# A change to a kernel

A Trainium2 kernel in raw Bass. Each change is traced through the code before it is run; then its result is given, and at the end why.

## The inputs

From the reference program:

~~~python
kernel_name = 'mk_vit_tower_d2_tok_img1024_r4_e839d7'
~~~

The reference program's inputs, by name, type and shape:

~~~text
x: float32 [16, 3, 96, 96]
L0_tok_ln1_w: float32 [768]
L0_tok_ln1_b: float32 [768]
L0_tok_lin_w: float32 [768, 256]
L0_tok_lin_b: float32 [256]
L0_tok_ln2_w: float32 [256]
L0_tok_ln2_b: float32 [256]
L0_tok_pos_embedding: float32 [1, 37, 256]
L0_tok_cls_token: float32 [1, 1, 256]
L0_attn_Wq: float32 [256, 256]
L0_attn_bq: float32 [256]
L0_attn_Wkv: float32 [32, 256]
L0_attn_bkv: float32 [32]
L0_attn_Wo: float32 [256, 256]
L0_attn_bo: float32 [256]
L0_ffn_gate_w: float32 [256, 8]
L0_ffn_gate_bias: float32 [8]
L0_ffn_w_gate: float32 [8, 256, 128]
L0_ffn_w_up: float32 [8, 256, 128]
L0_ffn_w_down: float32 [8, 128, 256]
L0_ffn_sw_gate: float32 [256, 256]
L0_ffn_sw_up: float32 [256, 256]
L0_ffn_sw_down: float32 [256, 256]
L1_attn_Wq: float32 [256, 256]
L1_attn_bq: float32 [256]
L1_attn_Wk: float32 [256, 256]
L1_attn_Wv: float32 [256, 256]
L1_attn_bv: float32 [256]
L1_attn_Wo: float32 [256, 256]
L1_attn_bo: float32 [256]
L1_attn_lna_w: float32 [256]
L1_attn_lnc_w: float32 [16]
L1_attn_lnd_w: float32 [16]
L1_attn_Wlq: float32 [16, 16]
L1_attn_blq: float32 [16]
L1_attn_Wlk: float32 [16, 16]
L1_attn_blk: float32 [16]
L1_attn_Wlv: float32 [16, 16]
L1_attn_blv: float32 [16]
L1_attn_temp: float32 []
L1_attn_threshold: float32 []
L1_attn_factor: float32 []
L1_ffn_w_gate: float32 [768, 256]
L1_ffn_w_up: float32 [768, 256]
L1_ffn_w_down: float32 [256, 768]
~~~

## The kernel

This version passes the check below. Parts that the changes do not touch are left out, as marked.

~~~python
from contextlib import ExitStack
import concourse.bass as bass
from concourse import mybir
F32 = mybir.dt.float32
ALU = mybir.AluOpType
ACT = mybir.ActivationFunctionType
AX = mybir.AxisListType
P = 128
B = 16
NG = 6
T = NG * NG + 1
PS = 16
NC = 3
D = 256
KD = D // P
HD = 16
NH = 8
NT = B * T
TT = 5
LAST = NT - (TT - 1) * P
NP = TT * P
CB = B // 2
CH = CB * T
KW = NH * T
G3 = 3 * T
QROWS = 4 * 2 * NH * T + 48
RT = 5
SLOTS = CB + 1
R = 2 * NH * T
NE = 8
EI = 128
NX = NE + 2
FI = 768
FC = FI // P
FN = FC * NT
UC = [(c, min(c + 512, FN)) for c in range(0, FN, 512)]
PARTS = [(c, min(c + 1024, FN)) for c in range(0, FN, 1024)]
SIG_STEPS = 65536.0
I32, U16 = mybir.dt.int32, mybir.dt.uint16
BLK = 32
NB = D // BLK
EPS = 1e-5
SM = HD ** -0.5
MAGIC = 1.5 * 2.0 ** 23
QA = 32767.0
QWT = 7.0
TINY = 1e-12
HP = NT // 2
TF = 2 * NH
CF = B * TF
DEQUANTISE = [()] + [tuple((k // 5, k % 5) for k in range(5 * e // 3, 5 * (e + 1) // 3)) for e in range(9)] + [()]
KSCALE = HD ** -0.25
POOL_HEADS = (2, 5, 5)
N_CONSTS = 1
N_COLS = 3 + 4 + 3
N_SMALL_W = 3 + 3 + 1
N_ATTN_W = 6 + 1 + 1
PK = 2 * NC
PV = NC * PS * PS
DA = D + 1 + NG
POOL_WINDOWS = 4
DVE_CHUNKS = 4
TR = T + 2
def fills():
    def channel(c):
        f.extend((("xp", 2 * c + half, g), "act") for g in range(2) for half in range(2))
    f = [(("ad", t), "act") for t in range(TT)]
    f.append((("ln",), "act"))
    channel(0)
    f.append((("cs",), "act"))
# ... lines 71 to 78 stand in the diff
    f.append((("wn",), "dve"))
    f.append((("bl",), "dve"))
    f.append((("bq",), "act"))
    f.extend((("wT", n), "act") for n in ("q0", "o0"))
    f.append((("wkvT",), "act"))
    f.extend((("pw", n), "act") for n in range(2))
    for i in range(3):
        f.append((("xT", 0, i), "act"))
    f.append((("k0",), "dve"))
    for g in range(6):
        f.append((("q0", g), "act" if g % 2 else "dve"))
    for u in range(2):
        f.extend((("S", u, j), "dve") for j in range(4))
        if not u:
            f.append((("v0",), "dve"))
    for u in range(2):
        f.extend((("PT", u, t), "act" if u == 0 or t % 2 == 0 else "dve") for t in range(RT))
        if u:
            f.append((("wo", 0, 0), "dve"))
        f.extend((("PV", u, g), "act") for g in range(2))
    f.extend((("wo", 0, j), "dve") for j in range(1, 3))
    f.extend((("wc", n), "act") for n in ("q", 1, 2, 3))
    for i in range(3):
        f.append((("xT", 1, i), "act"))
    f.extend((("lg", c), "act") for c in range(2))
    f.append((("lgT",), "act"))
    for e in range(NX + 1):
        if e < NX:
            for c in range(2):
                f.append((("g", e, c), "act"))
                f.append((("u", e, c), "dve"))
        if 1 <= e <= NE or e == NX:
            for i in range(3):
                f.append((("d", min(e - 1, NE), i), "dve"))
    f.extend((("fw", n), "dve" if n % 2 else "act") for n in range(6))
    f.extend((("wT", n), "act") for n in ("v1", "o1"))
    f.append((("cst",), "act"))
    for i in range(3):
        f.append((("xT", 2, i), "dve" if i == 1 else "act"))
    us = range(2)
    f.extend((("nc", "k", 1, u), "act") for u in us)
    for u in us:
        f.append((("nc", "q", 1, u), "dve"))
        f.append((("nv", 1, u), "act"))
    f.extend((("nc", "k", 2, u), "act") for u in us)
    f.extend((("vt", u), "act") for u in us)
    for a in (1, 2, 3):
        f.append((("fS", a, 0), "dve"))
        f.append((("fV", a), "act"))
        f.append((("fS", a, 1), "dve"))
        if a == 1:
            f.extend((("vr", 0, j), "dve") for j in range(4))
            f.extend((("vr", 1, j), "act" if j < 2 else "dve") for j in range(4))
        else:
            f.extend((("out", a - 1, u), "act") for u in us)
        f.extend((("fPT", a, u), "act") for u in us)
        if a == 1:
            f.extend((("nv", 2, u), "act") for u in us)
        if a == 1:
            f.append((("nc", "k", 3, 0), "act"))
        if a == 3:
            f.append((("df",), "dve"))
        f.extend((("O", a, u), "dve") for u in us)
        if a == 1:
            f.append((("nc", "k", 3, 1), "act"))
        f.extend((("OT", a, u), "dve") for u in us)
        if a < 3:
            f.extend((("nc", "q", a + 1, u), "dve") for u in us)
        if a == 1:
            f.extend((("nv", 3, u), "act") for u in us)
    f.extend((("out", 3, u), "dve") for u in us)
    for i in range(3):
        f.append((("wo", 1, i), "dve"))
    f.extend((("fw", n), "act") for n in range(6, 9))
    for i in range(3):
        f.append((("xT", 3, i), "dve" if i == 1 else "act"))
    f.extend((("ga", o, c), "act") for o in range(FC) for c in range(2))
    f.append((("mx", 1), "dve"))
    f.extend((("up", c), "act") for c in range(len(UC)))
    f.extend((("mx", n), "dve") for n in (2, 3, 4))
    f.extend((("dn", t), "dve") for t in range(TT))
    return f
FILLS = fills()
FILL = {key: n for n, (key, _) in enumerate(FILLS)}
assert len(FILL) == len(FILLS)
NTH = {}
for _who in ("act", "dve", "rates"):
    for _n, _key in enumerate(k for k, w in FILLS if w == _who):
# ... lines 167 to 171 left out
def build(nc, i, out):
    with ExitStack() as ctx:
# ... lines 174 to 180 left out
        BIG = XI + PK * NT + 3 * KD * NE * EI
# ... lines 182 to 191 left out
        patT = cut(big, PK * NT).rearrange("p (k t) -> p k t", k=PK)
        patT_bt = patT.rearrange("p k (b t) -> p k b t", t=T)
# ... lines 194 to 202 left out
        assert at[0] <= XI + PK * NT
# ... lines 204 to 217 left out
        assert PK * D == FC * D and 2 * VX + FC * D >= at[0] - 2 * FC * D
        lin_w = fraw[2].rearrange("p (k n) -> p k n", k=PK)
# ... lines 220 to 348 left out
        image_of_ready = sem("image_of_ready")
# ... lines 350 to 352 left out
        weights_centred = sem("weights_centred")
        weights_centred_pool = sem("weights_centred_pool")
# ... lines 355 to 393 left out
        def filled(eng, key):
            eng.wait_ge(bank_filled, FILL[key] + 1)
        def emptied(eng, key):
            who, nth = NTH[key]
            eng.wait_ge(emptied_by[who], nth)
        def bank_of(key):
            return banks[FILL[key] % 8]
        def take(eng, key):
            filled(eng, key)
            return bank_of(key)
# ... lines 404 to 409 left out
        def _(sp):
# ... lines 411 to 413 left out
            for c in range(NC):
                sp.dma_start(imv[0:96, c, :], im[c]).then_inc(images_in[c], 16)
                if c == 0:
                    for n in range(NC):
                        sp.dma_start(lin_w[:, 2 * n:2 * n + 2, :], lw[n]).then_inc(patch_w_in, 16)
# ... lines 419 to 462 left out
        def _(pool):
# ... lines 464 to 498 left out
            pool.tensor_copy(image_of[:, 0:NT].rearrange("p (b t) -> p b t", t=T)[:, :, 1:T].rearrange("p b (g w) -> p b g w", g=NG),
                             ident[0:96, 0:96].rearrange("p (b g) -> p b g", b=B).unsqueeze(3).to_broadcast([96, B, NG, NG])
                             ).then_inc(image_of_ready, 1)
# ... lines 502 to 509 left out
            for k in range(DVE_CHUNKS, PK):
                v = lin_w[:, k, :]
                link(pool.tensor_scalar(v, v, ln_cols[:, k // 2, 0, k % 2:k % 2 + 1], 1.0, ALU.mult, ALU.mult))
                pool.tensor_tensor(v, v, mean_row, ALU.subtract).then_inc(weights_centred_pool, 1)
# ... lines 514 to 571 left out
        def _(act):
# ... lines 573 to 599 left out
            def channel(c):
                for g in range(2):
                    for k in (2 * c, 2 * c + 1):
                        b = take(act, ("xp", k, g))
# ... lines 604 to 863 left out
        def _(dve):
# ... lines 865 to 923 left out
            def centred_weights(k):
                dve.scalar_tensor_tensor(out=lin_w[:, k, :], in0=lin_w[:, k, :], scalar=ln_cols[:, k // 2, 0, k % 2:k % 2 + 1],
                                         in1=mean_row, op0=ALU.mult, op1=ALU.subtract).then_inc(weights_centred, 1)
# ... lines 927 to 930 left out
            for k in range(DVE_CHUNKS):
# ... lines 932 to 960 left out
            def embedded(j):
                n, ts = (P if j < 2 else LAST), tiles_of(j)
                for t in ts:
                    key = ("y", t if j == 0 else 2 * j)
                    b = take(dve, key)
                    ins = dve.scalar_tensor_tensor(out=h[0:n, t, :], in0=b[0:n, (t - key[1]) * D:(t - key[1] + 1) * D],
# ... lines 967 to 969 left out
                emptied(dve, key)
# ... lines 971 to 1223 left out
            def keys_normed(u):
                dve.wait_ge(keys_rooted, u + 1)
                b = bank_of(("nc", "k", 1, u))
# ... lines 1227 to 1370 left out
            maximum(1, 2 * FC)
            link(scale_from(1, scale(0)))
            for lo, hi in PARTS:
                if hi > (FC - 1) * NT:
                    emptied(dve, ("ga", FC - 1, 1))
                dve.tensor_scalar(gate_int[:, lo:hi], gate[:, lo:hi], qs[:, 1, 1:2], None, ALU.mult).then_inc(gate_on_grid, 1)
            link(dve.tensor_scalar(qs[:, 5, 0:1], scale(1), 1.0 / SIG_STEPS, None, ALU.mult))
            unit_over_range(3, qs[:, 5, 0:1])
            up_maximum(0)
            def gated(n):
                lo, hi = PARTS[n]
                dve.wait_ge(sig_done, n + 1)
                return dve.tensor_tensor(sig[:, lo:hi], sig_int[:, lo:hi], gate_int[:, lo:hi], ALU.mult)
            def part_of(buf, n):
                lo, hi = PARTS[n]
                return buf[:, lo:hi]
            made = mark(gated(0))
            up_maximum(1)
            after(made)
            part_maximum(0, part_of(sig, 0))
            up_maximum(2)
            made = mark(gated(1))
            up_maximum(3)
            after(made)
            part_maximum(1, part_of(sig, 1))
            made = mark(gated(2))
            up_maximum(4)
            after(made)
            part_maximum(2, part_of(sig, 2))
            made = mark(gated(3))
            up_maximum(5)
            link(up_maximum(6))
            dve.tensor_reduce(mx[:, 2:3], up_part[:, 0:len(UC)], AX.X, ALU.max).then_inc(mx_ready, 1)
            after(made)
            link(part_maximum(3, part_of(sig, 3)))
            maximum(3, len(PARTS))
            scale_from(2, scale(0)).then_inc(up_scaled, 1)
            dve.wait_ge(up_scaled, 1)
            scale_from(3, qs[:, 5, 0:1]).then_inc(silu_scaled, 1)
            dve.wait_ge(silu_scaled, 1)
            def multiplied(n):
                emptied(dve, ("up", min(2 * n + 1, len(UC) - 1)))
                return dve.tensor_tensor(part_of(gate, n), part_of(silu_int, n), part_of(up_int, n), ALU.mult)
            dve.tensor_tensor(qs[:, 5, 1:2], scale(3), scale(2), ALU.mult)
            grid = mark(dve.tensor_scalar(part_of(silu_int, 0), part_of(sig, 0), qs[:, 3, 1:2], None, ALU.mult))
            for n in range(len(PARTS)):
                if n == 0:
                    after(grid)
                else:
                    dve.wait_ge(silu_on_grid, n)
                made = mark(multiplied(n))
                if n == 0:
                    unit_over_range(4, qs[:, 5, 1:2])
                else:
                    ins = part_maximum(n - 1, part_of(gate, n - 1))
                after(made)
            link(part_maximum(len(PARTS) - 1, part_of(gate, len(PARTS) - 1)))
            maximum(4, len(PARTS))
            link(scale_from(4, qs[:, 5, 1:2]))
            pieces = [(0, FC // 2, 0), (FC // 2, FC, 0)] + [(0, FC, t) for t in range(1, TT)]
            pieces = [gate.rearrange("p (o t) -> p o t", o=FC)[:, lo:hi, t * P:min((t + 1) * P, NT)] for lo, hi, t in pieces]
            made = mark(on_grid(pieces[0], 4))
            for n, v in enumerate(pieces):
                of_this = made
                if n + 1 < len(pieces):
                    made = mark(on_grid(pieces[n + 1], 4))
                after(of_this)
                integers(v).then_inc(o_ready, 1)
            for t in range(TT):
                n = rows_of(t)
                b = take(dve, ("dn", t))
                empty(dve.scalar_tensor_tensor(out=h[0:n, t, :], in0=b[0:n, 0:D], scalar=qs[0:n, 4, 0:1], in1=h[0:n, t, :],
                                               op0=ALU.mult, op1=ALU.add))
        @block.tensor
        def _(pe):
            at_fill = [0]
            def fill(key):
                n = FILL[key]
                assert n == at_fill[0], key
                at_fill[0] += 1
                if n >= 8:
                    emptied(pe, FILLS[n - 8][0])
                return banks[n % 8]
            def full(ins):
                ins.then_inc(bank_filled, 1)
            def keep_awake(b, n):
                for _ in range(n):
                    pe.matmul(b[:, 0:P], ones[:, :], ident[:, :], start=True, stop=True)
            def product(out_, pairs):
                for n, (a_, b_) in enumerate(pairs):
                    ins = pe.matmul(out_, a_, b_, start=(n == 0), stop=(n == len(pairs) - 1))
                return ins
            pe.wait_ge(consts_ready, N_CONSTS)
            for t in range(TT):
                b = fill(("ad", t))
                if t == 0:
                    keep_awake(b, 4)
                    pe.wait_ge(table_ready, 1)
                    pe.wait_ge(pos_in, 64)
                full(product(b[:, 0:DA], [(token_all[:, t * P:(t + 1) * P], table)]))
            b = fill(("ln",))
            pe.wait_ge(ln_in, 32)
            by_channel = ln_rows.rearrange("p (m c) -> p c m", c=NC)
            for c in range(NC):
                ins = pe.transpose(b[:, 4 * c:4 * c + 4], by_channel[:, c, :], ident[0:4, 0:4])
            full(ins)
            def channel(c):
                for g in range(2):
                    pe.wait_ge(windows_pool, POOL_WINDOWS * c + (POOL_WINDOWS if g else 3))
                    if g:
                        pe.wait_ge(windows_act, c + 1)
                    for half in range(2):
                        b = fill(("xp", 2 * c + half, g))
                        for w in range(3):
                            ins = pe.transpose(b[:, 96 * w:96 * w + 96], patches[c][:, 3 * g + w, half * P:(half + 1) * P],
                                               ident[0:96, 0:96])
                        full(ins)
            channel(0)
            b = fill(("cs",))
            emptied(pe, ("ln",))
            pe.wait_ge(patch_w_in, 16 * NC)
            full(product(b[0:2, 0:D], [(ln_cols[:, k // 2, :, k % 2], lin_w[:, k, :]) for k in range(PK)]))
            emptied(pe, ("cs",))
            for v, key in enumerate((("mr",), ("cr",))):
# ... lines 1495 to 1501 stand in the diff
                mats = ((0, cc_), (1, cc_), (2, ci))
                w8 = [wl8[:, n, :, :].rearrange("p h d -> p (h d)") for n in range(3)]
                b = fill(("wl",))
                pe.wait_ge(wl8_ready, 1)
                for m, (n, c_) in enumerate(mats):
                    product(b[:, m * P:(m + 1) * P], [(w8[n], c_)])
                full(product(b[:, 3 * P:4 * P], [(ci, w8[1])]))
                b = fill(("wn",))
                full(product(b[:, 0:P], [(ci, w8[2])]))
                b = fill(("bl",))
                for m, (n, c_) in enumerate((*mats, (1, ci))):
                    ins = product(b[:, m:m + 1], [(c_, blr[:, n:n + 1])])
# ... lines 1514 to 1538 stand in the diff
                ins = product(b[:, t * NG:(t + 1) * NG], [(image_of[:, t * P:(t + 1) * P], rstd[0:96, 0:NG])])
            full(ins)
            embedding((2, 3))
            embedding((4,))
            small_matrices()
            pe.wait_ge(attn_w_in, 16 * N_ATTN_W)
            def attn_weight(n):
                b = fill(("wT", n))
                for k in range(KD):
                    for o in range(KD):
                        ins = pe.transpose(b[:, k * D + o * P:k * D + (o + 1) * P], raw[n][:, o, k * P:(k + 1) * P], ident[:, :])
                full(ins)
            attn_weight("q0")
            attn_weight("o0")
            b = fill(("wkvT",))
            for k in range(KD):
                ins = pe.transpose(b[:, 2 * HD * k:2 * HD * (k + 1)], raw_kv[0:2 * HD, k * P:(k + 1) * P], ident[0:2 * HD, 0:2 * HD])
            full(ins)
            q_, k_, v_, nk, nv = range(5)
            emptied(pe, ("bl",))
            for n in range(2):
                if n:
                    emptied(pe, ("pw", 0))
                b = fill(("pw", n))
                for m, (left, right) in enumerate(((nk, KEY_POWER[n]), (nv, (OWN, TWICE)[n]), (nv, (q_, INTO_Q[0])[n]))):
                    ins = product(b[:, m * P:(m + 1) * P], [(wlT[:, left, :], wlT[:, right, :])])
                full(ins)
            def composed_weights(n, name, m):
                b = fill(("wc", n))
                for k in range(KD):
                    for o in range(KD):
                        ins = product(b[:, k * D + o * P:k * D + (o + 1) * P],
                                      [(raw[name][:, o, k * P:(k + 1) * P], wlT[:, m, :])])
                full(ins)
            def turn(n, ready, awake=0):
                for j in range(3):
                    b = fill(("xT", n, j))
                    if j == 0:
                        keep_awake(b, awake)
                    for t in range(2 * j, min(2 * j + 2, TT)):
                        pe.wait_ge(xn_ready, (ready - 1) * TT + t + 1)
                        for k in range(KD):
                            at_ = (t % 2) * D + k * P
                            ins = pe.transpose(b[:, at_:at_ + P], xn[:, t, k * P:(k + 1) * P], ident[:, :])
                    if (n, j) == (3, 2):
                        pe.wait_ge(mx_ready, 1)
                        ins = pe.transpose(b[:, D:D + P], mx[:, 0:1].to_broadcast([P, P]), ident[:, :])
                    full(ins)
            def columns(key, w, cols_, ready=None):
                b = fill(key)
                if ready is not None:
                    if ready == 2:
                        keep_awake(b, 8)
                    pe.wait_ge(x_integers, ready)
                n = cols_.stop - cols_.start
                full(product(b[:, 0:n], [(w(k), xT[:, k, cols_]) for k in range(KD)]))
            turn(0, 1, awake=2)
            emptied(pe, ("wkvT",))
            emptied(pe, ("xT", 0, 2))
            xq = xT[:, :, 0:NT].rearrange("p k (u c) -> p k u c", u=2)
            def by_quadrant(b, at_, w, m=2 * HD):
                for k in range(KD):
                    for j in range(4):
                        ins = pe.matmul(b[32 * j:32 * j + m, at_:at_ + 4 * T].rearrange("p (u c) -> p u c", u=2),
                                        w(k), xq[:, k, :, 2 * j * T:2 * (j + 1) * T],
                                        start=(k == 0), stop=(k == KD - 1))
                return ins
            b = fill(("k0",))
            full(by_quadrant(b, 0, lambda k: wkvT[:, k, :, :].rearrange("p n d -> p (n d)")))
            for g in range(6):
                b = fill(("q0", g))
                for x in range(min(3, 2 * NH - 3 * g)):
                    n = 3 * g + x
                    m = min(2 * HD, D - n * HD)
                    ins = by_quadrant(b, x * 4 * T, lambda k: wT["q0"][:, k, n * HD:n * HD + m], m)
                full(ins)
            def values_of_tokens():
                b = fill(("v0",))
                for u in range(2):
                    for g in range(3):
# ... lines 1619 to 1623 left out
            def attention_scores(u):
                bs_ = [fill(("S", u, j)) for j in range(4)]
                for t in range(RT):
                    for s in range(2):
                        for j in range(4):
                            rows = slice(32 * j, 32 * j + HD)
                            row = (2 * u + s) * R + t * P
                            ins = pe.matmul(bs_[j][:, (2 * t + s) * T:(2 * t + s + 1) * T],
# ... lines 1632 to 1757 left out
            def projection(key, w):
                u = key[-1]
                b = fill(key)
# ... lines 1761 to 1934 left out
~~~

## The check

Each version is built for the chip and then run in the instruction-level simulator with its race detector on. The run must end, and the outputs must be finite and agree with the reference within bounds. A version can fail by a data race, a semaphore race, a deadlock, NaN or inf, wrong values, a read of memory that it has not written, or a refusal by the build. The simulator fills memory that was never written with NaN and refuses most reads of bytes that still belong to an earlier tile. The race detector takes semaphore waits and drains, with what follows from them, as order. Queue order serves between TensorE's matmuls and transposes, except in the row-tile case below; on another engine it does not order a compute instruction's write after an earlier compute instruction's read, whatever the distance. It also counts as data races, when nothing orders them, two engines on one PSUM bank and 32-partition quadrant, reads included; two matmuls from different row tiles of one tiling mode into one bank and quadrant; and two Pool instructions in which different Q7 cores both read or both write the same 16 partitions, the cores being counted from each operand's start partition. A wait on an engine's compute instruction covers its earlier compute instructions. Most reads of SBUF or PSUM bytes last written under another tensor's name are refused, padding included.

## Change 1, to the kernel above

~~~diff
--- before.py
+++ after.py
@@ -71,8 +71,8 @@
     f.append((("mr",), "act"))
     f.append((("cr",), "dve"))
     channel(1)
+    f.extend((("y", t), "dve") for t in range(2))
     channel(2)
-    f.extend((("y", t), "dve") for t in range(2))
     f.append((("rt",), "rates"))
     f.extend((("y", t), "dve") for t in (2, 4))
     f.append((("wl",), "dve"))
@@ -1495,7 +1495,24 @@
                 b = fill(key)
                 full(product(b[:, 0:D], [(ident[0:2, v:v + 1].to_broadcast([2, P]), col_sums)]))
             channel(1)
+            first_banks = [fill(("y", t)) for t in range(2)]
+            def embedding_of_first(ks):
+                for k in ks:
+                    if k < DVE_CHUNKS:
+                        pe.wait_ge(weights_centred, k + 1)
+                    else:
+                        pe.wait_ge(weights_centred_pool, k + 1 - DVE_CHUNKS)
+                    for g in range(2):
+                        emptied(pe, ("xp", k, g))
+                    for t in range(2):
+                        ins = pe.matmul(first_banks[t][:, 0:D], patT[:, k, t * P:(t + 1) * P], lin_w[:, k, :],
+                                        start=(k == 0), stop=(k == PK - 1))
+                        if k == PK - 1:
+                            full(ins)
+            pe.wait_ge(image_of_ready, 1)
+            embedding_of_first(range(2))
             channel(2)
+            embedding_of_first(range(2, PK))
             def small_matrices():
                 ci = rep_i.rearrange("p h d -> p (h d)")
                 cc_ = rep_c.rearrange("p h d -> p (h d)")
@@ -1514,25 +1531,12 @@
                 full(ins)
                 b = fill(("bq",))
                 full(product(b[:, 0:2 * NH], [(bq8.rearrange("p n d -> p (n d)"), ident[0:2 * NH, 0:2 * NH])]))
-            bs_ = [fill(("y", t)) for t in range(2)]
-            for k in range(PK):
-                if k < DVE_CHUNKS:
-                    pe.wait_ge(weights_centred, k + 1)
-                else:
-                    pe.wait_ge(weights_centred_pool, k + 1 - DVE_CHUNKS)
-                for g in range(2):
-                    emptied(pe, ("xp", k, g))
-                for t in range(2):
-                    ins = pe.matmul(bs_[t][:, 0:D], patT[:, k, t * P:(t + 1) * P], lin_w[:, k, :], start=(k == 0), stop=(k == PK - 1))
-                    if k == PK - 1:
-                        full(ins)
             def embedding(ts):
                 b = fill(("y", ts[0]))
                 for t in ts:
                     rows = P if t < TT - 1 else LAST
                     ins = product(b[0:rows, (t % 2) * D:(t % 2 + 1) * D], [(patT[:, k, t * P:t * P + rows], lin_w[:, k, :]) for k in range(PK)])
                 full(ins)
-            pe.wait_ge(image_of_ready, 1)
             b = fill(("rt",))
             pe.wait_ge(rstd_ready, 1)
             for t in range(TT):
~~~

### Trace

1. The hunks in order.
 - Hunk 1, `fills()`: keys `("y",0)` and `("y",1)` move from after `channel(2)` to before it. This changes the fill numbers and banks of these two keys and of channel 2's keys, and the waits derived from them.
 - Hunk 2, PE: after `channel(1)`, `first_banks` opens two banks, `embedding_of_first` is defined, and `image_of_ready` is waited for. Chunks 0 and 1 are multiplied, `channel(2)` runs, then chunks 2 to 5. It touches `patT`, `lin_w`, `weights_centred`, `weights_centred_pool`, `emptied` of the `xp` keys, and `bank_filled` through `full`.
 - Hunk 3, PE: the old loop over six chunks and the old place of the `image_of_ready` wait are removed.

2. Numbers from the new list. `ad` takes 0 to 4, `ln` 5, channel 0 takes 6 to 9, `cs` 10, `mr` 11, `cr` 12, channel 1 takes 13 to 16. Then `y0` is 17 and `y1` is 18. Channel 2 appends g outer, half inner: `xp(4,0)` 19, `xp(5,0)` 20, `xp(4,1)` 21, `xp(5,1)` 22. `rt` is 23, `y2` 24, `y4` 25, `wl` 26. The order of PE `fill` calls is y0, y1, the four `xp`, `rt`, so `assert n == at_fill[0]` holds at each.

3. Do the banks collide? 17 % 8 = 1 and 18 % 8 = 2 hold y0 and y1. Channel 2 uses banks 3, 4, 5, 6, `rt` uses 7, and `y2` uses 0. The next users of 1 and 2 are fills 25 and 26, which wait for `emptied` of fills 17 and 18. Two groups are open across four transposes, but in other banks. The Trainium skill's PSUM page says `first_mm` clears bits only in its own 2 KiB bank, so the partial sums of y0 and y1 keep their bits. Each group occupies 256 fp32 columns of one bank. The split accumulation is numerically sound.

4. Do the bank-reuse waits resolve? `fill(("y",0))` waits for fill 9, `xp(1,1)`. `fill(("y",1))` waits for fill 10, `cs`. Channel 2 waits for fills 11 to 14: `mr`, `cr`, `xp(2,0)`, `xp(3,0)`. All of those were filled and signalled before y0 opened, so their consumers can proceed. The dve sequence numbers stay cr, y0, y1, and the act sequence of `xp` keys is unchanged relative to itself. No cycle arises here.

5. Are the early operands ready? For k = 0, PE waits `weights_centred >= 1`, and for k = 1 `>= 2`; the printed DVE loop over `DVE_CHUNKS` supplies these from `ln_cols`, `mean_row` and `lin_w`. `emptied(pe, ("xp", k, g))` for k = 0, 1 covers the copies into `patT`. `image_of_ready` comes from a Pool `tensor_copy` on `ident`; what Pool waits for just before it is in left-out lines. The wait still stands before `rt`, which reads `image_of`. The `patT` and `lin_w` reads are guarded.

6. The counting semaphore needs its own check, because a key is now opened before others but closed after them. `full` is `ins.then_inc(bank_filled, 1)`, an anonymous count. A consumer uses `eng.wait_ge(bank_filled, FILL[key] + 1)`, which assumes that closing order equals fill order. After `channel(1)` the count is 17 (fills 0 to 16). `embedding_of_first(range(2))` calls `full` only if `k == PK - 1`, i.e. k = 5, so for k = 0, 1 it adds nothing and the count stays 17.

7. Channel 2 by hand. PE closes `xp(4,0)`: count 18. `xp(5,0)`: 19. `xp(4,1)`: 20. `xp(5,1)`: 21. The waits that ACT makes in `b = take(act, ("xp", k, g))` are: `xp(4,0)` needs 20, `xp(5,0)` needs 21, `xp(4,1)` needs 22, `xp(5,1)` needs 23. The first two can pass, late but on filled banks. The third needs 22 while the count stands at 21.

8. Can PE supply the 22nd increment? It enters `embedding_of_first(range(2, PK))`. k = 2 and k = 3 need channel 1's evacuations and `weights_centred` 3 and 4. At k = 4 it waits `weights_centred_pool >= 1`, then `emptied(pe, ("xp", 4, 0))`, which can pass, then `emptied(pe, ("xp", 4, 1))`. That last wait needs the act count of `xp(4,1)`, whose evacuation stands behind ACT's wait for 22. The next `full` on PE is y0's at k = 5, later on the same queue. So PE waits for ACT, ACT for `bank_filled` 22, and only PE past this point can raise it.

9. Could something open the cycle? Channel 2 itself does not block: `windows_pool` and `windows_act` feed it as before, and its bank waits were closed in step 4. The printed `full` is the only increment of `bank_filled` shown, and `emptied_by["act"]` counts ACT evacuations in `FILLS` order, so `xp(4,1)` cannot be counted before it is taken. In the former order channel 2 had fills 17 to 20 and closed at 18 to 21, exactly what `filled` asked for; y0 and y1 closed after them as 22 and 23.

10. A second effect is that DVE's `take(dve, ("y", 0))` needs only 18, which `xp(4,0)`'s close reaches while y0 is half accumulated in bank 1. If DVE gets there, its read races PE's chunks 2 onwards. Whether `embedded(0)` comes before a wait for `rt` (24) is in left-out lines; the scalar operand of that instruction is also left out. A fill order with `rt` behind y0 and y1 suggests the rates are consumed first, but this cannot be settled from the printed code. The race is possible, not certain.

11. Weighing: the early DVE take is conditional on unseen lines. The cycle PE `emptied(xp(4,1))` → ACT `bank_filled >= 22` → PE `full` of y0 exists on every schedule and follows from printed lines. The forecast is a hang in the tokens-embedding phase, with the partial-bank race a lesser alternative.

Verdict before the run: it deadlocks (chance of passing: 3 in 100).

### Result

The version deadlocked.

~~~text
DeadlockException: Deadlock detected!
simulate(): machine quiescent with 22 timeline(s) still parked — deadlock:
  core 0 I-175: parked on SemWait { wait: SyncWait { sync_type: semaphore, id: 157, ant_name: Some("temps_ready"), wait_mode: sem_ge_imm, wait_value: Some(1), wait_reg: None }, receive_overhead_ns: 35 }
  core 0 I-1802: parked on SemWait { wait: SyncWait { sync_type: semaphore, id: 101, ant_name: Some("act_emptied"), wait_mode: sem_ge_imm, wait_value: Some(19), wait_reg: None }, receive_overhead_ns: 29 }
  core 0 I-310: parked on SemWait { wait: SyncWait { sync_type: semaphore, id: 100, ant_name: Some("bank_filled"), wait_mode: sem_ge_imm, wait_value: Some(22), wait_reg: None }, receive_overhead_ns: 8 }
[cut]
~~~

## Trying a fix

Steps 6 to 8 found it. I-310 is ACT's take of `xp(4,1)`, wanting `bank_filled` 22; I-1802 is PE's `emptied` of that key, `act_emptied` 19. The message is cut afterwards. Fill numbers must follow closing order, so the moved `fills()` line is undone and the banks reserved early.

~~~diff
--- before.py
+++ after.py
@@ -72,6 +72,6 @@
     f.append((("cr",), "dve"))
     channel(1)
+    channel(2)
     f.extend((("y", t), "dve") for t in range(2))
-    channel(2)
     f.append((("rt",), "rates"))
     f.extend((("y", t), "dve") for t in (2, 4))
@@ -1496,5 +1496,7 @@
                 full(product(b[:, 0:D], [(ident[0:2, v:v + 1].to_broadcast([2, P]), col_sums)]))
             channel(1)
-            first_banks = [fill(("y", t)) for t in range(2)]
+            for t in range(2):
+                emptied(pe, FILLS[FILL[("y", t)] - 8][0])
+            first_banks = [bank_of(("y", t)) for t in range(2)]
             def embedding_of_first(ks):
                 for k in ks:
@@ -1513,4 +1515,6 @@
             embedding_of_first(range(2))
             channel(2)
+            for t in range(2):
+                fill(("y", t))
             embedding_of_first(range(2, PK))
             def small_matrices():
~~~

Channel 2 becomes fills 17 to 20 in banks 1 to 4, closing at 18 to 21 as ACT asks; y0 and y1 are 21 and 22 in banks 5 and 6, closing at 22 and 23. This also raises the count that DVE's `take` of y0 names from 18 to 22. The early accumulation stays. New is a wait for `xp(2,0)` and `xp(3,0)` before channel 2; both are already closed, so only an unseen ACT dependency on channel 2 could block it. Chance of passing: 91 in 100.

The patched version passed the check.

The run confirms that the cycle is gone in the simulator; the patched version was not run on a chip. The patch cures the fault: closes again follow fill order, and chunks 0 and 1 are still multiplied before `channel(2)`. PE now waits for the evacuations of `xp(2,0)` and `xp(3,0)` before those chunks, where change 1 waited for them only at the last two fills of channel 2. The hunks were not tested singly.

## Why change 1 failed

The rule comes from the code: `bank_filled` is one anonymous count and `filled` waits for `FILL[key] + 1`, so the wait stands for the close of the key's own bank only if banks are closed in fill order, whenever they are opened. Before the change these lines were protected because both y banks were opened and closed after channel 2. A chip executing these same waits would hang too (not run): the increment that each of the two waits needs stands behind the other wait.

The trace in hindsight. The forecast was right, and steps 6 to 8 decided it. Step 3 miscounts: channel 2 makes twelve transposes, three into each of four banks, not four; its conclusion about the banks does not depend on that number. Step 10 rested on left-out lines and a guess about the order of rates and `embedded(0)`; the run does not settle whether DVE would read a partly summed bank. In the patched version that doubt is gone: `take(dve, ("y", 0))` needs 22, which is reached by y0's own close, after channel 2's 21.

To carry over. When an accumulation is opened early and closed after other banks, and consumers wait on a single count derived from the opening order, recount which close each wait really meets and whether the producer waits for that consumer before its next close.
